# A change to a kernel

A Trainium2 kernel in raw Bass. Each change is traced through the code before it is run; then its result is given, and at the end why.

## The inputs

From the reference program:

~~~python
kernel_name = 'mk_recurrent_d2_jaxref_r8_1ba477'
~~~

The reference program's inputs, by name, type and shape:

~~~text
L0_attn_x: float32 [1, 2048, 256]
L0_attn_W_qkv: float32 [768, 256]
L0_attn_W_out: float32 [256, 256]
L0_ffn_weight: float32 [256, 256]
L0_ffn_bias: float32 [256]
L1_attn_qkv_w: float32 [768, 256]
L1_attn_qkv_b: float32 [768]
L1_attn_out_w: float32 [256, 256]
L1_attn_out_b: float32 [256]
L1_attn_alibi_slopes: float32 [16]
L1_ffn_gate_w: float32 [8, 256]
L1_ffn_gate_b: float32 [8]
L1_ffn_w1: float32 [8, 512, 256]
L1_ffn_b1: float32 [8, 512]
L1_ffn_w2: float32 [8, 256, 256]
L1_ffn_b2: float32 [8, 256]
~~~

## The kernel

This version passes the check below. Parts that the changes do not touch are left out, as marked.

~~~python
from contextlib import ExitStack
import concourse.bass as bass
from concourse import mybir
F32, F16, BF16 = mybir.dt.float32, mybir.dt.float16, mybir.dt.bfloat16
ALU = mybir.AluOpType
ACT = mybir.ActivationFunctionType
AX = mybir.AxisListType
P = 128
S, D = 2048, 256
H, HD = 16, 16
KK = D // P
NT = S // P
CH = 512
NC = S // CH
TC = CH // P
E, I = 8, 256
WS = 16.0
LN_EPS = 1e-5
L0_EPS = 1e-9
POS = 12
SPLITS = ((0, 0, 0, 1, 1, 2), (0, 1, 2, 0, 1, 0))
ROWS_A = POS + 6 * HD
ROWS_B = ROWS_A + 3
A_ORDER = (3, 0, 1, 2)
B_ORDER = (0, 3, 2, 1)
N_A = [TC * (a + 1) for a in A_ORDER]
N_B = [TC * (b + 1) for b in B_ORDER]
OFF_A = [sum(N_A[:s]) for s in range(NC)]
OFF_B = [sum(N_B[:s]) for s in range(NC)]
PER_HEAD = sum(N_A)
RING = 5
LAG = 3
STEPS = 16
UNITS = (((0, 0, 0, 0, 4, 2, 4, 6, 7), (1, 1, 0, 8, 12, 2, 12, 14, 15)),
         ((2, 0, 1, 1, 7, 1, 7, 9, 13),),
         ((3, 1, 1, 1, 7, 1, 7, 9, 13),),
         ())
FILLS = ((), ((0, 0, 0, 14, 15),), ((1, 0, 1, 14, 15),), ((2, 1, 0, 8, 9), (3, 1, 1, 12, 13)))
T_HEADS, T_RCP, T_NORM, T_MAXT, T_MAXC = 2, 3, 4, 6, 7
def share(n, t, steps):
    return range(min(n, n * t // steps), min(n, n * (t + 1) // steps))
def ds(start, size):
    return bass.ds(start, size)
def build(nc, x, w_qkv0, w_out0, w_ffn, b_ffn, w_qkv1, b_qk1, b_v1, w_out1, b_out1, slopes, pos_rows, pick,
          masks, ident, sel, gate_w, gate_b, w1, b1, w2, b2, out):
    ctx = ExitStack()
    with ctx:
        def sb(name, shape, dt=F32):
            return ctx.enter_context(nc.sbuf_tensor(name, shape, dt))
        def sem(name):
            return ctx.enter_context(nc.semaphore(name))
        XO = sb("XO", [P, NT, D])
        ACC = sb("ACC", [P, NT, D])
        XTH = sb("XTH", [P, KK, S], F16)
        XTL = sb("XTL", [P, KK, S], F16)
# ... lines 56 to 58 left out
        VV = sb("VV", [P, NT, D])
        OPS = sb("OPS", [P, 4, 2, S], BF16)
        PR = sb("PR", [P, RING, CH])
        YT = sb("YT", [P, 2, KK, CH])
        U = sb("U", [P, 2, CH])
        VS = sb("VS", [P, 2, NT, 32])
        STG = sb("STG", [P, 2048])
        WO1 = sb("WO1", [P, KK, D])
        POSR = sb("POSR", [POS, 2, S], BF16)
        PICK = sb("PICK", [POS, 2, 4])
        SLB = sb("SLB", [POS, H])
        SLR = sb("SLR", [POS, H])
        SLP = sb("SLP", [POS, 3, H], BF16)
        SCL = sb("SCL", [POS, 2, H])
        MASK = sb("MASK", [P, 3, P], BF16)
        IDN = sb("IDN", [P, P])
        SEL = sb("SEL", [P, HD + 1])
        MV = sb("MV", [P, NT, 2])
        BST = sb("BST", [P, TC, 6])
        RSTD = sb("RSTD", [P, NT])
        VEPS = sb("VEPS", [P, NT])
        HALF = sb("HALF", [P, NT])
        ONE1 = sb("ONE1", [1, 2, P])
        ONES = sb("ONES", [P, 1])
        ZERO = sb("ZERO", [P, P], BF16)
        NIL = sb("NIL", [P, 1])
        ONEB = sb("ONEB", [P, CH], BF16)
        BROW = sb("BROW", [1, 3, D])
        GBR = sb("GBR", [1, E])
        BQK = sb("BQK", [P, 4])
        CAR = sb("CAR", [P, 4, 1])
        TH = sb("TH", [P, 2, CH])
        GT = sb("GT", [P, 2, CH])
        PM = sb("PM", [P, 2, TC, NC])
        NM = sb("NM", [P, 2, TC])
        NR = sb("NR", [P, 2, 2, TC])
        NP = sb("NP", [P, 2, 3, TC], BF16)
        MT = sb("MT", [12, 2, P], BF16)
        RC = sb("RC", [P, 2, TC])
        GW = sb("GW", [P, KK, E])
        GWH = sb("GWH", [P, KK, E], F16)
        GWL = sb("GWL", [P, KK, E], F16)
        LG = sb("LG", [P, NT, E])
        TOP = sb("TOP", [P, 4, NT])
        WE = sb("WE", [P, NT, E])
        WES = sb("WES", [P, NT, E])
# ... lines 105 to 108 left out
        EX = ops32[:, 0:2048].rearrange("p (m n) -> p m n", m=4)
        RE = ops32[:, 2048:4096].rearrange("p (m n) -> p m n", m=4)
        PH = ops32[:, 4096:6144].rearrange("p (m n) -> p m n", m=4)
        KV = ops32[:, 6144:7168].rearrange("p (m n) -> p m n", m=2)
        KC = ops32[:, 7168:8192].rearrange("p (m n) -> p m n", m=2)
        pr32 = PR[:, :, :].rearrange("p r n -> p (r n)")
        NUM = pr32[:, 0:1024].rearrange("p (m n) -> p m n", m=2)
        DEN = pr32[:, 1024:2048].rearrange("p (m n) -> p m n", m=2)
        yt32 = YT[:, :, :, :].rearrange("p a b n -> p (a b n)")
        WQH = yt32[:, 0:768].bitcast(F16).rearrange("p (k n) -> p k n", k=KK)
        RT = yt32[:, 768:1280].rearrange("p (a t e) -> p a t e", a=4, t=NT)
        WQL = U[:, :, :].rearrange("p a n -> p (a n)")[:, 0:768].bitcast(F16).rearrange("p (k n) -> p k n", k=KK)
        WET = pr32[0:E, 0:S]
        B2 = pr32[0:E, S:S + D]
        TQ = pr32[:, 0:2 * CH].rearrange("p (m n) -> p m n", m=2)
        KVC = YT[:, 0]
        XN = ACC[:, 0:TC, :]
# ... lines 126 to 129 left out
        FH = vv32[:, 1536:1792].bitcast(F16).rearrange("p (k n) -> p k n", k=KK)
        FL = vv32[:, 1792:2048].bitcast(F16).rearrange("p (k n) -> p k n", k=KK)
        WO0 = vv32[:, 2048:2560].rearrange("p (k n) -> p k n", k=KK)
        WF = vv32[:, 2560:3072].rearrange("p (k n) -> p k n", k=KK)
        QF = vv32[:, 3072:3584].rearrange("p (k n) -> p k n", k=KK)
        NF = vv32[:, 3584:4096].rearrange("p (k n) -> p k n", k=KK)
        QV = ops32[:, 0:2048].rearrange("p (m n) -> p m n", m=4)
        QR = ops32[:, 2048:4096].rearrange("p (m n) -> p m n", m=4)
        QP = ops32[:, 4096:7168].bitcast(BF16).rearrange("p (m j n) -> p m j n", m=4, j=3)
        parts = nc.dram_tensor("qk_parts", (2, 3, D, S), BF16, kind="Internal").ap()
        x1_dram = nc.dram_tensor("x1_rows", (P, NT, D), F32, kind="Internal").ap()
        PS = [ctx.enter_context(nc.psum_tensor(f"bank{i}", [P, CH], F32)) for i in range(8)]
        MTP = PS[7][0:3 * TC, 256:256 + P // 2].bitcast(BF16)
# ... lines 143 to 170 left out
        scl, opa_rows, vs_ready, a_scored, a_reduced = (
            sem("scl"), sem("opa_rows"), sem("vs_ready"), sem("a_scored"), sem("a_reduced"))
        row_max, max_part, mt_ps, mt_copied, b_scored = (
            sem("row_max"), sem("max_part"), sem("mt_ps"), sem("mt_copied"), sem("b_scored"))
        b_exped, pv_done, u_ready, o_ps, o_rc = (
            sem("b_exped"), sem("pv_done"), sem("u_ready"), sem("o_ps"), sem("o_rc"))
        o_normed, up_ps, th_done, th1, glu_read = (
            sem("o_normed"), sem("up_ps"), sem("th_done"), sem("th1"), sem("glu_read"))
        y_ready, ye_ps, ye_added, carry, ot_ps = (
            sem("y_ready"), sem("ye_ps"), sem("ye_added"), sem("carry"), sem("ot_ps"))
# ... lines 181 to 187 left out
        mrow = [sem(f"mrow{s}") for s in range(NC)]
        x_in = [sem(f"x_in{c}") for c in range(NC)]
        block = ctx.enter_context(nc.Block())
        def wait(eng, semaphore, count):
            if not (isinstance(count, int) and count <= 0):
                eng.wait_ge(semaphore, count)
        def slots_of_loop(run, eng):
            def fresh(value, least):
                return eng.snap(eng.to_reg(value), min_val=least, max_val=H // 2 - 2 + least)
            run(0, 0, 0)
            with eng.Fori(0, H // 2 - 1) as i:
                for u in range(2):
                    for s in range(NC):
                        if (u, s) != (0, 0):
                            run(fresh(i, 0), u, s)
                run(fresh(i + 1, 1), 0, 0)
            for u in range(2):
                for s in range(NC):
                    if (u, s) != (0, 0):
                        run(H // 2 - 1, u, s)
        def prev_of(i, u, s):
            if s:
                return i, u, s - 1
            if u:
                return i, 0, NC - 1
            if isinstance(i, int) and i == 0:
                return None
            return i - 1, 1, NC - 1
        def finds_maxima(i, u):
            return not (isinstance(i, int) and 2 * i + u == H - 1)
        @block.sync
        def _(sp):
# ... lines 220 to 230 left out
            with sp.Fori(0, NC) as c:
                for m in range(4):
                    side, half = m // 2, m % 2
                    sp.wait_ge(qk_p2, 4 * c + m + 1)
                    sp.dma_start(parts[side, :, half * P:half * P + P, ds(c * CH, CH)].rearrange("j f t -> f j t"),
                                 QP[:, m, :, :]).then_inc(parts_out, 16)
            def load_a(h, par):
                for side in range(2):
                    row = POS
                    for part in SPLITS[side]:
                        sp.dma_start(OPS[row:row + HD, par, side, :],
                                     parts[side, part, ds(HD * h, HD), :]).then_inc(opa_in[par], 16)
                        row += HD
            def copy_b(h, par, times):
                sp.wait_ge(opa_in[par], 16 * 12 * times)
                sp.wait_ge(ones_rows, 2)
                sp.wait_ge(opa_rows, 2 * h + 2)
                sp.dma_start(OPS[0:ROWS_A, 2 + par, :, :], OPS[0:ROWS_A, par, :, :]).then_inc(opb_in[par], 16)
            def rows_out(par, s, k):
                sp.wait_ge(mt_copied, k)
                a = A_ORDER[s]
                sp.dma_start(OPS[ROWS_A:ROWS_B, 2 + par, 0, CH * a:CH * a + CH].rearrange("j (q t) -> j q t", q=TC),
                             MT[:, s % 2, :]).then_inc(mrow[s], 16)
            sp.wait_ge(parts_out, 16 * 16)
            load_a(0, 0)
# ... lines 256 to 259 left out
            def slot(i, u, s):
                h = 2 * i + u
                prev = prev_of(i, u, s)
                if prev and finds_maxima(*prev[:2]):
                    rows_out((prev[1] + 1) % 2, prev[2], NC + NC * (2 * prev[0] + prev[1]) + prev[2] + 1)
                if s == 1:
                    if not (isinstance(i, int) and h + 2 >= H):
                        load_a(h + 2, u)
                    if not (isinstance(i, int) and h + 1 >= H):
                        copy_b(h + 1, 1 - u, i + 1 + u)
            slots_of_loop(slot, sp)
            sp.wait_ge(a_scored, PER_HEAD * H)
            sp.wait_ge(x1_spill, 16 * NC)
            sp.dma_start(ops32[:, 0:4096], x1_dram.rearrange("p t d -> p (t d)")).then_inc(x1_in, 16)
# ... lines 274 to 279 left out
        def _(pool):
# ... lines 281 to 289 left out
            pool.memset(CAR[:, :, :], 0.0).then_inc(memset_done, 1)
            pool.memset(VS[:, :, :, HD + 1:32], 0.0).then_inc(memset_done, 1)
            pool.memset(VS[:, :, :, HD:HD + 1], 1.0).then_inc(memset_done, 1)
            def rstd(k, tiles):
                pool.wait_ge(var_eps, k)
                pool.tensor_tensor(RSTD[:, tiles], VEPS[:, tiles], HALF[:, 0:TC], ALU.pow).then_inc(rstd_done, 1)
# ... lines 296 to 298 left out
            def front(c):
                for m in range(2):
                    wait(pool, phi_q, 2 * c + m + 1)
                    wait(pool, scan_k, 2 * c + m + 1)
                    wait(pool, outT, 2 * c)
                    pool.tensor_tensor(DEN[:, m, :], PH[:, 2 + m, :], KC[:, m, :], ALU.mult).then_inc(nd, 1)
                    wait(pool, nd, 2 * c + m + 1)
                    pool.tensor_scalar(DEN[:, m, :], DEN[:, m, :], L0_EPS, None, ALU.add).then_inc(nd2, 1)
                    wait(pool, scan_kv, 2 * c + m + 1)
                    pool.tensor_tensor(NUM[:, m, :], PH[:, 2 + m, :], KVC[:, m, :], ALU.mult).then_inc(numden, 1)
            def back(c):
                for r in range(2):
                    wait(pool, gate_mid, 2 * c + r + 1)
                    xs = XO[:, ds(TC * c + 2 * r, 2), :].rearrange("p t d -> p (t d)")
                    pool.tensor_tensor(xs, xs, GT[:, r, :], ALU.add).then_inc(x1_add, 1)
                rstd(NC + c + 1, ds(TC * c, TC))
# ... lines 315 to 319 left out
            def fetch(e, half):
                pool.dma_start(STG[:, 1024 * half:1024 * half + 1024], w1[:, ds(1024 * e, 1024)])\
                    .then_inc(stage_in[half], 16)
            def split(e, half, turn):
                st = STG[:, 1024 * half:1024 * half + 1024]
                pool.wait_ge(stage_in[half], 16 * turn + 16)
                pool.tensor_scalar(st, st, WS, 0.0, ALU.mult, ALU.add).then_inc(w1h_done, 1)
                pool.wait_ge(w1h_done, 2 * e + 1)
                pool.tensor_copy(W1H[:, ds(1024 * e, 1024)], st).then_inc(w1h_done, 1)
                pool.wait_ge(w1h_done, 2 * e + 2)
                pool.tensor_tensor(W1L[:, ds(1024 * e, 1024)], st, W1H[:, ds(1024 * e, 1024)],
                                   ALU.subtract).then_inc(w1l_done, 1)
# ... lines 332 to 341 left out
            def rows(h, par):
                for side in range(2):
                    pool.tensor_tensor(OPS[0:POS, par, side, :], POSR[:, side, :],
                                       SCL[:, side, ds(h, 1)].broadcast_to([POS, S]), ALU.mult).then_inc(opa_rows, 1)
            def values(h, par):
                pool.tensor_copy(VS[:, par, :, 0:HD], VV[:, :, ds(HD * h, HD)]).then_inc(vs_ready, 1)
            nought = NIL[:, 0:1].broadcast_to([P, TC])
            def maxima(par, k):
                pool.wait_ge(row_max, k)
                pool.tensor_tensor(NP[:, par, 0, :], NM[:, par, :], nought, ALU.add).then_inc(max_part, 1)
                pool.wait_ge(max_part, 5 * k - 4)
                pool.tensor_tensor(NR[:, par, 0, :], NM[:, par, :], NP[:, par, 0, :], ALU.subtract).then_inc(max_part, 1)
                pool.wait_ge(max_part, 5 * k - 3)
                pool.tensor_tensor(NP[:, par, 1, :], NR[:, par, 0, :], nought, ALU.add).then_inc(max_part, 1)
                pool.wait_ge(max_part, 5 * k - 2)
                pool.tensor_tensor(NR[:, par, 1, :], NR[:, par, 0, :], NP[:, par, 1, :], ALU.subtract).then_inc(max_part, 1)
                pool.wait_ge(max_part, 5 * k - 1)
                pool.tensor_tensor(NP[:, par, 2, :], NR[:, par, 1, :], nought, ALU.add).then_inc(max_part, 1)
# ... lines 360 to 372 left out
            def slot(i, u, s):
                h = 2 * i + u
                for unit, _, _, _, _, _, _, _, _ in UNITS[s]:
                    m = NC * h + unit
                    pool.wait_ge(th_done, m + 1)
                    pool.tensor_tensor(TH[:, unit % 2, :], TH[:, unit % 2, :], ONES[:, 0:1].broadcast_to([P, CH]), ALU.add)\
                        .then_inc(th1, 1)
                if s == 1:
                    if not (isinstance(i, int) and h + 2 >= H):
                        rows(h + 2, u)
                    if not (isinstance(i, int) and h + 1 >= H):
                        values(h + 1, 1 - u)
                if finds_maxima(i, u):
                    maxima(s % 2, NC * (h + 1) + s + 1)
# ... lines 387 to 394 left out
        def _(act):
# ... lines 396 to 415 left out
            def high(c, k0):
                for k in range(KK):
                    wait(act, xt_ps, k0 + KK * c + k + 1)
                    act.activation(XTH[:, k, ds(CH * c, CH)], PS[k][:, :], ACT.Copy).then_inc(xth, 1)
            def front(c):
                high(c, 0)
                for n, (m, t) in enumerate(((0, 0), (1, 1), (2, 4), (3, 5))):
                    wait(act, proj, 6 * c + t + 1)
                    wait(act, phi_k if m < 2 else phi_q, 2 * c)
                    bank = PS[2 + t % 4]
                    act.activation(EX[:, m, :], bank[:, :], ACT.Exp, scale=1 / WS).then_inc(exps, 1)
                    act.activation(RE[:, m, :], bank[:, :], ACT.Relu, scale=1 / WS).then_inc(relus, 1)
            def back(c):
                for r in range(2):
                    wait(act, z_ps, 2 * c + r + 1)
                    act.activation(TH[:, r, :], PS[6][:, :], ACT.Tanh, scale=0.5).then_inc(gate_th, 1)
# ... lines 432 to 439 left out
            act.activation(WQH[:, :, :].rearrange("p k n -> p (k n)"), STG[:, 0:1536], ACT.Copy, scale=WS).then_inc(wq1h, 1)
            act.activation(GWH[:, :, :], GW[:, :, :], ACT.Copy, scale=WS).then_inc(wq1h, 1)
            act.wait_ge(phi_q, 2 * NC)
            act.wait_ge(scan_kv, 2 * NC)
            act.wait_ge(numden, 2 * NC)
            for c in range(NC):
                high(c, KK * NC)
                for m in range(4):
# ... lines 448 to 454 left out
                    wait(act, qk_v, 4 * c + m + 1)
                    act.activation(QP[:, m, 0, :], QV[:, m, :], ACT.Copy).then_inc(qk_p0, 1)
                for m in range(4):
                    wait(act, qk_r1, 4 * c + m + 1)
                    act.activation(QP[:, m, 1, :], QR[:, m, :], ACT.Copy).then_inc(qk_p1, 1)
                for r in range(2):
                    wait(act, v_ps, 2 * c + r + 1)
                    act.activation(VV[:, ds(TC * c + 2 * r, 2), :].rearrange("p t d -> p (t d)"), PS[6 + r][:, :],
                                   ACT.Copy, scale=1 / WS).then_inc(v_copied, 1)
            act.wait_ge(route, 1)
            act.activation(TOP[:, 3, :], TOP[:, 2, :], ACT.Exp).then_inc(expd, 1)
            for c in range(NC):
                act.wait_ge(wet_ps, c + 1)
                act.activation(WET[:, CH * c:CH * c + CH], PS[4 + c % 2][0:E, :], ACT.Copy).then_inc(wet_copied, 1)
            for r in range(NT // 2):
                act.wait_ge(b2_ps, r + 1)
                act.activation(ACC[:, 2 * r:2 * r + 2, :].rearrange("p t d -> p (t d)"), PS[4 + r % 2][:, :],
                               ACT.Copy).then_inc(acc_init, 1)
            def max_rows(par, k, dma):
                act.wait_ge(mt_ps, k)
                if dma is not None:
                    act.wait_ge(*dma)
                act.activation(MT[:, par, :], MTP, ACT.Copy).then_inc(mt_copied, 1)
            for s in range(NC):
                max_rows(s % 2, s + 1, (mrow[s - 2], 16) if s >= 2 else None)
            def slot(i, u, s):
                h = 2 * i + u
                n = NC * h + s
                prev = prev_of(i, u, s)
                for t in range(STEPS):
                    for k in share(N_B[s], t, STEPS - 2):
                        idx = PER_HEAD * h + OFF_B[s] + k
                        j = k
                        off = P * max(0, j - TC * B_ORDER[s])
                        act.wait_ge(b_scored, idx + 1)
                        if k >= RING:
                            act.wait_ge(pv_done, idx + 1 - RING)
                        act.activation(PR[:, (OFF_B[s] + k) % RING, off:CH], PS[2 + (OFF_B[s] + k) % 2][:, off:CH],
                                       ACT.Exp).then_inc(b_exped, 1)
                    for unit, f, _, _, _, _, t_tanh, _, _ in UNITS[s]:
                        if t == t_tanh:
                            m = NC * h + unit
                            act.wait_ge(up_ps, 2 * m + 1)
                            if not (isinstance(m, int) and m < 2):
                                act.wait_ge(glu_read, m - 1)
                            act.activation(TH[:, unit % 2, :], PS[5][:, :], ACT.Tanh, scale=0.851 / WS,
                                           bias=B1T[:, ds(i, 1), f:f + 1].rearrange("p a b -> p (a b)"))\
                                .then_inc(th_done, 1)
                    if t == T_MAXC and prev and finds_maxima(*prev[:2]):
                        ph, q = 2 * prev[0] + prev[1], prev[2]
                        sent = (mrow[q - 2], 16 * (ph + 2)) if q >= 2 else (mrow[q + 2], 16 * (ph + 1))
                        max_rows(q % 2, NC * (ph + 1) + q + 1, sent)
                act.wait_ge(pv_done, PER_HEAD * h + OFF_B[s] + N_B[s])
                act.activation(U[:, s % 2, :], PS[4][:, :], ACT.Copy).then_inc(u_ready, 1)
            slots_of_loop(slot, act)
            for q in range(NT // 4):
                for r in range(2):
                    if r == 0:
                        act.wait_ge(ye_added, NC * H)
                    wait(act, fin_a, 2 * q)
                    act.activation(TH[:, r, :], ACC[:, ds(4 * q + 2 * r, 2), :].rearrange("p t d -> p (t d)"), ACT.Tanh,
                                   scale=0.5).then_inc(fin_th, 1)
                    wait(act, ot_ps, 2 * q + r + 1)
                    wait(act, fin_ps, 2 * q)
                    act.activation(TQ[:, r, :], PS[r][:, :], ACT.Copy).then_inc(ot_copied, 1)
        @block.vector
        def _(dve):
            def norm_stats(c, k0):
                for t in range(TC):
                    dve.bn_stats(BST[:, t, :], XO[:, ds(TC * c + t, 1), :].rearrange("p a d -> p (a d)"))\
                        .then_inc(stats, 1)
                for t in range(TC):
                    dve.wait_ge(stats, 2 * TC * (k0 + c) + TC)
                    dve.bn_aggr(MV[:, ds(TC * c + t, 1), :].rearrange("p a d -> p (a d)"), BST[:, t, :]).then_inc(stats, 1)
                dve.wait_ge(stats, 2 * TC * (k0 + c) + 2 * TC)
                dve.tensor_scalar(VEPS[:, ds(TC * c, TC)], MV[:, ds(TC * c, TC), 1:2].rearrange("p a d -> p (a d)"),
                                  LN_EPS, None, ALU.add).then_inc(var_eps, 1)
            def norm_apply(c, k0):
                dve.wait_ge(rstd_done, k0 + c + 1)
                if not (isinstance(c, int) and k0 + c == 0):
                    dve.wait_ge(xt_ps, KK * (k0 + c))
                for t in range(TC):
                    dve.tensor_scalar(XN[:, t, :],
                                      XO[:, ds(TC * c + t, 1), :].rearrange("p a d -> p (a d)"),
                                      MV[:, ds(TC * c + t, 1), 0:1].rearrange("p a d -> p (a d)"),
                                      RSTD[:, ds(TC * c + t, 1)], ALU.subtract, ALU.mult).then_inc(xn, 1)
            def low(c, k0):
                for k in range(KK):
                    wait(dve, xth, k0 + KK * c + k + 1)
                    dve.tensor_tensor(XTL[:, k, ds(CH * c, CH)], PS[k][:, :], XTH[:, k, ds(CH * c, CH)],
                                      ALU.subtract).then_inc(xtl, 1)
# ... lines 546 to 677 left out
            def step(ins):
                ins.then_inc(rstep, 1)
                dve.wait_ge(rstep, step.n)
                step.n += 1
            step.n = 1
            dve.wait_ge(lg_copied, NC)
            RANK, TMP, FIRST, SECOND = RT[:, 0], RT[:, 1], RT[:, 2], RT[:, 3]
# ... lines 685 to 707 left out
            step(dve.tensor_tensor(SECOND, SECOND, TOP[:, 2, :].unsqueeze(2).broadcast_to([P, NT, E]), ALU.mult))
            step(dve.tensor_tensor(WE[:, :, :], FIRST, SECOND, ALU.add))
            dve.tensor_scalar(WES[:, :, :], WE[:, :, :], 0.5 / WS ** 2, None, ALU.mult).then_inc(we_done, 1)
            def reduce_a(h40, s, k):
                a = A_ORDER[s]
                xq, gg = k // (a + 1), k % (a + 1)
                width = CH if gg < a else P * (xq + 1)
                dve.wait_ge(a_scored, h40 + OFF_A[s] + k + 1)
                dve.tensor_reduce(PM[:, s % 2, xq, gg:gg + 1], PS[(OFF_A[s] + k) % 2][:, 0:width], AX.X, ALU.max)\
                    .then_inc(a_reduced, 1)
            def row_maxima(h40, s, k):
                a = A_ORDER[s]
                dve.wait_ge(a_reduced, h40 + OFF_A[s] + N_A[s])
                if not (isinstance(k, int) and k <= 2):
                    dve.wait_ge(mt_ps, k - 2)
                dve.tensor_reduce(NM[:, s % 2, :], PM[:, s % 2, :, 0:a + 1], AX.X, ALU.max, negate=True)\
                    .then_inc(row_max, 1)
            for s in range(NC):
                for k in range(N_A[s]):
                    reduce_a(0, s, k)
                row_maxima(0, s, s + 1)
            def heads_out(i, u, s, t):
                n = NC * (2 * i + u) + s
                o = PS[7][:, 0:TC * (HD + 1)].rearrange("p (q c) -> p q c", q=TC)
                if t == T_RCP:
                    dve.wait_ge(o_ps, n + 1)
                    dve.reciprocal(RC[:, s % 2, :], o[:, :, HD:HD + 1].rearrange("p q c -> p (q c)")).then_inc(o_rc, 1)
                else:
                    b = B_ORDER[s]
                    dve.wait_ge(o_rc, n + 1)
                    dve.tensor_tensor(XO[:, TC * b:TC * b + TC, ds(HD * (2 * i + u), HD)], o[:, :, 0:HD],
                                      RC[:, s % 2, :].unsqueeze(2).broadcast_to([P, TC, HD]), ALU.mult)\
                        .then_inc(o_normed, 1)
            def slot(i, u, s):
                h = 2 * i + u
                prev = prev_of(i, u, s)
                for t in range(STEPS):
                    if finds_maxima(i, u):
                        for k in share(N_A[s], t, STEPS):
                            reduce_a(PER_HEAD * (h + 1), s, k)
                    for unit, f, buf, _, _, _, _, t_gate, t_out in UNITS[s]:
                        m = NC * h + unit
                        if t == t_gate:
                            dve.wait_ge(th1, m + 1)
                            dve.scalar_tensor_tensor(GT[:, unit % 2, :], PS[5][:, :],
                                                     B1S[:, ds(i, 1), 0, f:f + 1].rearrange("p a b -> p (a b)"),
                                                     TH[:, unit % 2, :], ALU.add, ALU.mult).then_inc(glu_read, 1)
                        if t == t_out:
                            dve.wait_ge(up_ps, 2 * m + 2)
                            dve.wait_ge(glu_read, m + 1)
                            dve.scalar_tensor_tensor(YT[:, buf, f, :], PS[6][:, :],
                                                     B1S[:, ds(i, 1), 1, f:f + 1].rearrange("p a b -> p (a b)"),
                                                     GT[:, unit % 2, :], ALU.add, ALU.mult).then_inc(y_ready, 1)
                    for fill, buf, pair, _, t_add in FILLS[s]:
                        if t == t_add:
                            dve.wait_ge(ye_ps, NC * h + fill + 1)
                            for q in range(2):
                                tile = TC * (2 * u + buf) + 2 * pair + q
                                add = dve.scalar_tensor_tensor(
                                    ACC[:, tile, :], PS[7][:, D * q:D * q + D], WES[:, tile, ds(i, 1)],
                                    ACC[:, tile, :], ALU.mult, ALU.add)
                            add.then_inc(ye_added, 1)
                    if t in (T_RCP, T_NORM) and prev:
                        heads_out(*prev, t)
                if finds_maxima(i, u):
                    row_maxima(PER_HEAD * (h + 1), s, NC * (h + 1) + s + 1)
# ... lines 774 to 776 left out
            for t in (T_RCP, T_NORM):
                heads_out(H // 2 - 1, 1, NC - 1, t)
            dve.wait_ge(ye_added, NC * H)
            for q in range(NT // 4):
                for r in range(2):
# ... lines 782 to 791 left out
        def _(pe):
            mm = pe.matmul
            def transposes(c, k0):
                pe.wait_ge(xn, TC * (k0 + c) + TC)
                for k in range(KK):
                    for t in range(TC):
                        last = pe.transpose(PS[k][:, P * t:P * t + P],
                                            XN[:, t, P * k:P * k + P],
                                            IDN[:, :])
                    last.then_inc(xt_ps, 1)
            def pairs(out, weight, data, weight_first, last=True, first=True):
                for k in range(KK):
                    for j, (wp, dp) in enumerate(((0, 0), (1, 0), (0, 1))):
                        w, d = weight[wp](k), data[dp](k)
                        done = mm(out, w if weight_first else d, d if weight_first else w,
                                  start=first and k == 0 and j == 0, stop=last and k == KK - 1 and j == 2)
                return done
            def x_cols(c):
                return [lambda k: XTH[:, k, ds(CH * c, CH)], lambda k: XTL[:, k, ds(CH * c, CH)]]
            def x_tile(c, t):
                return [lambda k: XTH[:, k, ds(CH * c + P * t, P)], lambda k: XTL[:, k, ds(CH * c + P * t, P)]]
# ... lines 813 to 896 left out
                    last = mm(PS[4 + r % 2][:, D * q:D * q + D], WET[:, P * tile:P * tile + P], B2[:, :],
                              start=True, stop=True)
                last.then_inc(b2_ps, 1)
            def score_a(h40, par, s, k):
                a = A_ORDER[s]
                xq, gg = k // (a + 1), k % (a + 1)
                width = CH if gg < a else P * (xq + 1)
                idx = h40 + OFF_A[s] + k
                if not (isinstance(idx, int) and idx < 2):
                    pe.wait_ge(a_reduced, idx - 1)
                bank = PS[(OFF_A[s] + k) % 2]
                last = mm(bank[:, 0:width], OPS[0:ROWS_A, par, 0, P * (TC * a + xq):P * (TC * a + xq) + P],
                          OPS[0:ROWS_A, par, 1, CH * gg:CH * gg + width], start=True, stop=gg < a)
                if gg == a:
                    last = mm(bank[:, P * xq:P * xq + P], MASK[:, 0, :], MASK[:, 2, :], start=False, stop=True)
                last.then_inc(a_scored, 1)
            def turn_maxima(par, k):
                pe.wait_ge(max_part, 5 * k)
                pe.transpose(MTP, NP[:, par, :, :].rearrange("p j q -> p (j q)"), MASK[:, 2, :]).then_inc(mt_ps, 1)
            pe.wait_ge(cast_in, 32)
            pe.wait_ge(opa_in[0], 16 * 12)
            pe.wait_ge(opa_rows, 2)
            for s in range(NC):
                for k in range(N_A[s]):
                    score_a(0, 0, s, k)
                if s:
                    if s >= 2:
                        pe.wait_ge(mt_copied, s - 1)
                    turn_maxima((s - 1) % 2, s)
            pe.wait_ge(mt_copied, NC - 1)
            turn_maxima((NC - 1) % 2, NC)
            def score_b(h, u, s, k):
                b = B_ORDER[s]
                off = P * max(0, k - TC * b)
                idx = PER_HEAD * h + OFF_B[s] + k
                if not (isinstance(idx, int) and idx < 2):
                    pe.wait_ge(b_exped, idx - 1)
                if k == 0:
                    pe.wait_ge(mrow[A_ORDER.index(b)], 16 * h + 16)
                bank = PS[2 + (OFF_B[s] + k) % 2]
                last = mm(bank[:, off:CH], OPS[0:ROWS_B, 2 + u, 1, P * k:P * k + P],
                          OPS[0:ROWS_B, 2 + u, 0, CH * b + off:CH * b + CH], start=True, stop=k < TC * b)
                if k >= TC * b:
                    last = mm(bank[:, off:off + P], MASK[:, 1, :], MASK[:, 2, :], start=False, stop=True)
                last.then_inc(b_scored, 1)
            def value(h, u, s, k):
                b = B_ORDER[s]
                off = P * max(0, k - TC * b)
                idx = PER_HEAD * h + OFF_B[s] + k
                if k == 0:
                    if not (isinstance(idx, int) and idx == 0):
                        pe.wait_ge(u_ready, NC * h + s)
                    if b == 0:
                        mm(PS[4][:, :], ZERO[:, :], ONEB[:, :], start=True, stop=True, skip_group_check=True)
                pe.wait_ge(b_exped, idx + 1)
                quad = 32 * (k % TC)
                mm(PS[4][quad:quad + 32, off:CH], VS[:, u, k, :], PR[:, (OFF_B[s] + k) % RING, off:CH],
                   start=b > 0 and k < TC, stop=k >= TC * b, skip_group_check=True, tile_position=(0, quad))\
                    .then_inc(pv_done, 1)
            def heads_out(s):
                for q in range(TC):
                    last = mm(PS[7][:, (HD + 1) * q:(HD + 1) * q + HD + 1], U[:, s % 2, P * q:P * q + P], SEL[:, :],
                              start=True, stop=True)
                last.then_inc(o_ps, 1)
            def slot(i, u, s):
# ... lines 962 to 968 left out
                    pe.wait_ge(vs_ready, h + 1)
                    pe.wait_ge(w1l_done, i + 1)
                for t in range(STEPS):
                    aa = share(N_A[s], t, STEPS) if finds_maxima(i, u) else range(0)
                    bb = share(N_B[s], t, STEPS - 2)
                    for n in range(max(len(aa), len(bb))):
                        if n < len(aa):
                            score_a(PER_HEAD * (h + 1), 1 - u, s, aa[n])
                        if n < len(bb):
                            score_b(h, u, s, bb[n])
                            if bb[n] >= LAG:
                                value(h, u, s, bb[n] - LAG)
                    if t == STEPS - 2:
                        for k in range(N_B[s] - LAG, N_B[s] - 1):
                            value(h, u, s, k)
                    if t == STEPS - 1:
                        value(h, u, s, N_B[s] - 1)
                    if t == T_HEADS and prev:
                        n = NC * h + s
                        pe.wait_ge(u_ready, n)
                        if FILLS[prev[2]]:
                            pe.wait_ge(ye_added, NC * (2 * prev[0] + prev[1]) + FILLS[prev[2]][-1][0] + 1)
                        heads_out(prev[2])
                    if t == T_MAXT and prev and finds_maxima(*prev[:2]):
                        pe.wait_ge(o_normed, NC * h + s)
                        turn_maxima(prev[2] % 2, NC * (2 * prev[0] + prev[1] + 1) + prev[2] + 1)
                    for unit, f, _, t_g, t_l, rate, _, _, _ in UNITS[s]:
                        m = NC * h + unit
                        for part, start in ((0, t_g), (1, t_l)):
                            for j in range(max(0, rate * (t - start)), max(0, min(6, rate * (t - start + 1)))):
                                if j == 0 and not (isinstance(m, int) and m == 0):
                                    pe.wait_ge(y_ready if part else glu_read, m)
                                k, (wp, dp) = j // 3, ((0, 0), (1, 0), (0, 1))[j % 3]
                                col = ((part * 2 + f) * KK + k) * P
# ... lines 1003 to 1007 left out
                    for fill, buf, pair, t_f, _ in FILLS[s]:
                        if t == t_f:
                            pe.wait_ge(y_ready, NC * h + 2 * buf + 2)
                            if prev and finds_maxima(*prev[:2]):
                                pe.wait_ge(mt_copied, NC * (2 * prev[0] + prev[1] + 1) + prev[2] + 1)
                            pe.wait_ge(o_normed, NC * h + s)
                            if fill == 3:
                                pe.wait_ge(ye_added, NC * h + 3)
                            for q in range(2):
                                for f in range(KK):
# ... lines 1018 to 1023 left out
            pe.wait_ge(w2_in, 16)
            pe.wait_ge(mt_copied, NC)
            slots_of_loop(slot, pe)
            pe.wait_ge(u_ready, NC * H)
            pe.wait_ge(ye_added, NC * H)
            heads_out(NC - 1)
            pe.wait_ge(o_normed, NC * H)
            for n in range(NT // 2):
                r, q = n % 2, n // 2
                pe.wait_ge(ot_copied, max(0, n - 1))
                for k in range(KK):
                    for t in range(2):
# ... lines 1036 to 1047 left out
def _rows(w):
    import numpy as np
    return np.ascontiguousarray(w.reshape(w.shape[0] // P, P, *w.shape[1:]).swapaxes(0, 1))
# ... lines 1051 to 1070 left out
    return pos_rows.astype(np.float32), pick, masks.astype(np.float32), np.eye(P, dtype=np.float32), sel
def kernel(L0_attn_x, L0_attn_W_qkv, L0_attn_W_out, L0_ffn_weight, L0_ffn_bias, L1_attn_qkv_w, L1_attn_qkv_b,
# ... lines 1073 to 1092 left out
    for name, v in arrays.items():
        v = np.ascontiguousarray(v)
        feed["in_" + name] = v
        ins[name] = nc.dram_tensor("in_" + name, v.shape, mybir.dt.from_np(v.dtype), kind="ExternalInput").ap()
    out = nc.dram_tensor("out_rows", (1, S, D), F32, kind="ExternalOutput").ap()
# ... lines 1098 to 1100 left out
~~~

## The check

Each version is built for the chip and then run in the instruction-level simulator with its race detector on. The run must end, and the outputs must be finite and agree with the reference within bounds. A version can fail by a data race, a semaphore race, a deadlock, NaN or inf, wrong values, a read of memory that it has not written, or a refusal by the build. The simulator fills memory that was never written with NaN and refuses most reads of bytes that still belong to an earlier tile.

## Change 1, to the kernel above

~~~diff
--- before.py
+++ after.py
@@ -21,13 +21,11 @@
 SPLITS = ((0, 0, 0, 1, 1, 2), (0, 1, 2, 0, 1, 0))
 ROWS_A = POS + 6 * HD
 ROWS_B = ROWS_A + 3
-A_ORDER = (3, 0, 1, 2)
-B_ORDER = (0, 3, 2, 1)
-N_A = [TC * (a + 1) for a in A_ORDER]
-N_B = [TC * (b + 1) for b in B_ORDER]
-OFF_A = [sum(N_A[:s]) for s in range(NC)]
-OFF_B = [sum(N_B[:s]) for s in range(NC)]
-PER_HEAD = sum(N_A)
+ORDER = (0, 3, 1, 2)
+TILES = [TC * (a + 1) for a in ORDER]
+OFF = [sum(TILES[:s]) for s in range(NC)]
+PER_HEAD = sum(TILES)
+PER_SLOT = PER_HEAD // NC
 RING = 5
 LAG = 3
 STEPS = 16
@@ -35,10 +33,22 @@
          ((2, 0, 1, 1, 7, 1, 7, 9, 13),),
          ((3, 1, 1, 1, 7, 1, 7, 9, 13),),
          ())
-FILLS = ((), ((0, 0, 0, 14, 15),), ((1, 0, 1, 14, 15),), ((2, 1, 0, 8, 9), (3, 1, 1, 12, 13)))
-T_HEADS, T_RCP, T_NORM, T_MAXT, T_MAXC = 2, 3, 4, 6, 7
+FILLS = ((), ((0, 0, 0, 14, 15),), ((1, 0, 1, 14, 15),), ((2, 1, 0, 11, 12), (3, 1, 1, 14, 15)))
+T_MAXT, T_MAXC, T_HEADS, T_RCP, T_NORM = 5, 6, 7, 8, 9
 def share(n, t, steps):
     return range(min(n, n * t // steps), min(n, n * (t + 1) // steps))
+def tiles_at(s, t, steps=STEPS):
+    return [PER_SLOT * s + k for k in share(PER_SLOT, t, steps)]
+def steps_b(s):
+    return STEPS - 2 if s == NC - 1 else STEPS
+def values_after(tile):
+    n = tile - LAG
+    if n < 0 or n in OFF[1:]:
+        return []
+    return [n - 1, n] if n - 1 in OFF[1:] else [n]
+def place(n):
+    c = max(c for c in range(NC) if OFF[c] <= n)
+    return c, n - OFF[c]
 def ds(start, size):
     return bass.ds(start, size)
 def build(nc, x, w_qkv0, w_out0, w_ffn, b_ffn, w_qkv1, b_qk1, b_v1, w_out1, b_out1, slopes, pos_rows, pick,
@@ -248,7 +258,7 @@
                 sp.dma_start(OPS[0:ROWS_A, 2 + par, :, :], OPS[0:ROWS_A, par, :, :]).then_inc(opb_in[par], 16)
             def rows_out(par, s, k):
                 sp.wait_ge(mt_copied, k)
-                a = A_ORDER[s]
+                a = ORDER[s]
                 sp.dma_start(OPS[ROWS_A:ROWS_B, 2 + par, 0, CH * a:CH * a + CH].rearrange("j (q t) -> j q t", q=TC),
                              MT[:, s % 2, :]).then_inc(mrow[s], 16)
             sp.wait_ge(parts_out, 16 * 16)
@@ -477,20 +487,24 @@
                 act.activation(MT[:, par, :], MTP, ACT.Copy).then_inc(mt_copied, 1)
             for s in range(NC):
                 max_rows(s % 2, s + 1, (mrow[s - 2], 16) if s >= 2 else None)
+            def chunk_out(h, c):
+                act.wait_ge(pv_done, PER_HEAD * h + OFF[c] + TILES[c])
+                act.activation(U[:, c % 2, :], PS[4][:, :], ACT.Copy).then_inc(u_ready, 1)
             def slot(i, u, s):
                 h = 2 * i + u
-                n = NC * h + s
                 prev = prev_of(i, u, s)
                 for t in range(STEPS):
-                    for k in share(N_B[s], t, STEPS - 2):
-                        idx = PER_HEAD * h + OFF_B[s] + k
-                        j = k
-                        off = P * max(0, j - TC * B_ORDER[s])
+                    for tile in tiles_at(s, t, steps_b(s)):
+                        c, k = place(tile)
+                        idx = PER_HEAD * h + tile
+                        off = P * max(0, k - TC * ORDER[c])
                         act.wait_ge(b_scored, idx + 1)
-                        if k >= RING:
+                        if tile >= RING:
                             act.wait_ge(pv_done, idx + 1 - RING)
-                        act.activation(PR[:, (OFF_B[s] + k) % RING, off:CH], PS[2 + (OFF_B[s] + k) % 2][:, off:CH],
+                        act.activation(PR[:, tile % RING, off:CH], PS[2 + tile % 2][:, off:CH],
                                        ACT.Exp).then_inc(b_exped, 1)
+                        if tile - LAG + 1 in OFF[1:]:
+                            chunk_out(h, OFF.index(tile - LAG + 1) - 1)
                     for unit, f, _, _, _, _, t_tanh, _, _ in UNITS[s]:
                         if t == t_tanh:
                             m = NC * h + unit
@@ -504,8 +518,8 @@
                         ph, q = 2 * prev[0] + prev[1], prev[2]
                         sent = (mrow[q - 2], 16 * (ph + 2)) if q >= 2 else (mrow[q + 2], 16 * (ph + 1))
                         max_rows(q % 2, NC * (ph + 1) + q + 1, sent)
-                act.wait_ge(pv_done, PER_HEAD * h + OFF_B[s] + N_B[s])
-                act.activation(U[:, s % 2, :], PS[4][:, :], ACT.Copy).then_inc(u_ready, 1)
+                if s == NC - 1:
+                    chunk_out(h, s)
             slots_of_loop(slot, act)
             for q in range(NT // 4):
                 for r in range(2):
@@ -708,23 +722,24 @@
             step(dve.tensor_tensor(SECOND, SECOND, TOP[:, 2, :].unsqueeze(2).broadcast_to([P, NT, E]), ALU.mult))
             step(dve.tensor_tensor(WE[:, :, :], FIRST, SECOND, ALU.add))
             dve.tensor_scalar(WES[:, :, :], WE[:, :, :], 0.5 / WS ** 2, None, ALU.mult).then_inc(we_done, 1)
-            def reduce_a(h40, s, k):
-                a = A_ORDER[s]
+            def reduce_a(h40, tile):
+                c, k = place(tile)
+                a = ORDER[c]
                 xq, gg = k // (a + 1), k % (a + 1)
                 width = CH if gg < a else P * (xq + 1)
-                dve.wait_ge(a_scored, h40 + OFF_A[s] + k + 1)
-                dve.tensor_reduce(PM[:, s % 2, xq, gg:gg + 1], PS[(OFF_A[s] + k) % 2][:, 0:width], AX.X, ALU.max)\
+                dve.wait_ge(a_scored, h40 + tile + 1)
+                dve.tensor_reduce(PM[:, c % 2, xq, gg:gg + 1], PS[tile % 2][:, 0:width], AX.X, ALU.max)\
                     .then_inc(a_reduced, 1)
             def row_maxima(h40, s, k):
-                a = A_ORDER[s]
-                dve.wait_ge(a_reduced, h40 + OFF_A[s] + N_A[s])
+                a = ORDER[s]
+                dve.wait_ge(a_reduced, h40 + OFF[s] + TILES[s])
                 if not (isinstance(k, int) and k <= 2):
                     dve.wait_ge(mt_ps, k - 2)
                 dve.tensor_reduce(NM[:, s % 2, :], PM[:, s % 2, :, 0:a + 1], AX.X, ALU.max, negate=True)\
                     .then_inc(row_max, 1)
             for s in range(NC):
-                for k in range(N_A[s]):
-                    reduce_a(0, s, k)
+                for k in range(TILES[s]):
+                    reduce_a(0, OFF[s] + k)
                 row_maxima(0, s, s + 1)
             def heads_out(i, u, s, t):
                 n = NC * (2 * i + u) + s
@@ -733,7 +748,7 @@
                     dve.wait_ge(o_ps, n + 1)
                     dve.reciprocal(RC[:, s % 2, :], o[:, :, HD:HD + 1].rearrange("p q c -> p (q c)")).then_inc(o_rc, 1)
                 else:
-                    b = B_ORDER[s]
+                    b = ORDER[s]
                     dve.wait_ge(o_rc, n + 1)
                     dve.tensor_tensor(XO[:, TC * b:TC * b + TC, ds(HD * (2 * i + u), HD)], o[:, :, 0:HD],
                                       RC[:, s % 2, :].unsqueeze(2).broadcast_to([P, TC, HD]), ALU.mult)\
@@ -743,8 +758,8 @@
                 prev = prev_of(i, u, s)
                 for t in range(STEPS):
                     if finds_maxima(i, u):
-                        for k in share(N_A[s], t, STEPS):
-                            reduce_a(PER_HEAD * (h + 1), s, k)
+                        for tile in tiles_at(s, t):
+                            reduce_a(PER_HEAD * (h + 1), tile)
                     for unit, f, buf, _, _, _, _, t_gate, t_out in UNITS[s]:
                         m = NC * h + unit
                         if t == t_gate:
@@ -897,14 +912,15 @@
                     last = mm(PS[4 + r % 2][:, D * q:D * q + D], WET[:, P * tile:P * tile + P], B2[:, :],
                               start=True, stop=True)
                 last.then_inc(b2_ps, 1)
-            def score_a(h40, par, s, k):
-                a = A_ORDER[s]
+            def score_a(h40, par, tile):
+                c, k = place(tile)
+                a = ORDER[c]
                 xq, gg = k // (a + 1), k % (a + 1)
                 width = CH if gg < a else P * (xq + 1)
-                idx = h40 + OFF_A[s] + k
+                idx = h40 + tile
                 if not (isinstance(idx, int) and idx < 2):
                     pe.wait_ge(a_reduced, idx - 1)
-                bank = PS[(OFF_A[s] + k) % 2]
+                bank = PS[tile % 2]
                 last = mm(bank[:, 0:width], OPS[0:ROWS_A, par, 0, P * (TC * a + xq):P * (TC * a + xq) + P],
                           OPS[0:ROWS_A, par, 1, CH * gg:CH * gg + width], start=True, stop=gg < a)
                 if gg == a:
@@ -917,40 +933,42 @@
             pe.wait_ge(opa_in[0], 16 * 12)
             pe.wait_ge(opa_rows, 2)
             for s in range(NC):
-                for k in range(N_A[s]):
-                    score_a(0, 0, s, k)
+                for k in range(TILES[s]):
+                    score_a(0, 0, OFF[s] + k)
                 if s:
                     if s >= 2:
                         pe.wait_ge(mt_copied, s - 1)
                     turn_maxima((s - 1) % 2, s)
             pe.wait_ge(mt_copied, NC - 1)
             turn_maxima((NC - 1) % 2, NC)
-            def score_b(h, u, s, k):
-                b = B_ORDER[s]
+            def score_b(h, u, tile):
+                c, k = place(tile)
+                b = ORDER[c]
                 off = P * max(0, k - TC * b)
-                idx = PER_HEAD * h + OFF_B[s] + k
+                idx = PER_HEAD * h + tile
                 if not (isinstance(idx, int) and idx < 2):
                     pe.wait_ge(b_exped, idx - 1)
                 if k == 0:
-                    pe.wait_ge(mrow[A_ORDER.index(b)], 16 * h + 16)
-                bank = PS[2 + (OFF_B[s] + k) % 2]
+                    pe.wait_ge(mrow[c], 16 * h + 16)
+                bank = PS[2 + tile % 2]
                 last = mm(bank[:, off:CH], OPS[0:ROWS_B, 2 + u, 1, P * k:P * k + P],
                           OPS[0:ROWS_B, 2 + u, 0, CH * b + off:CH * b + CH], start=True, stop=k < TC * b)
                 if k >= TC * b:
                     last = mm(bank[:, off:off + P], MASK[:, 1, :], MASK[:, 2, :], start=False, stop=True)
                 last.then_inc(b_scored, 1)
-            def value(h, u, s, k):
-                b = B_ORDER[s]
+            def value(h, u, tile):
+                c, k = place(tile)
+                b = ORDER[c]
                 off = P * max(0, k - TC * b)
-                idx = PER_HEAD * h + OFF_B[s] + k
+                idx = PER_HEAD * h + tile
                 if k == 0:
                     if not (isinstance(idx, int) and idx == 0):
-                        pe.wait_ge(u_ready, NC * h + s)
+                        pe.wait_ge(u_ready, NC * h + c)
                     if b == 0:
                         mm(PS[4][:, :], ZERO[:, :], ONEB[:, :], start=True, stop=True, skip_group_check=True)
                 pe.wait_ge(b_exped, idx + 1)
                 quad = 32 * (k % TC)
-                mm(PS[4][quad:quad + 32, off:CH], VS[:, u, k, :], PR[:, (OFF_B[s] + k) % RING, off:CH],
+                mm(PS[4][quad:quad + 32, off:CH], VS[:, u, k, :], PR[:, tile % RING, off:CH],
                    start=b > 0 and k < TC, stop=k >= TC * b, skip_group_check=True, tile_position=(0, quad))\
                     .then_inc(pv_done, 1)
             def heads_out(s):
@@ -969,29 +987,31 @@
                     pe.wait_ge(vs_ready, h + 1)
                     pe.wait_ge(w1l_done, i + 1)
                 for t in range(STEPS):
-                    aa = share(N_A[s], t, STEPS) if finds_maxima(i, u) else range(0)
-                    bb = share(N_B[s], t, STEPS - 2)
-                    for n in range(max(len(aa), len(bb))):
-                        if n < len(aa):
-                            score_a(PER_HEAD * (h + 1), 1 - u, s, aa[n])
-                        if n < len(bb):
-                            score_b(h, u, s, bb[n])
-                            if bb[n] >= LAG:
-                                value(h, u, s, bb[n] - LAG)
-                    if t == STEPS - 2:
-                        for k in range(N_B[s] - LAG, N_B[s] - 1):
-                            value(h, u, s, k)
-                    if t == STEPS - 1:
-                        value(h, u, s, N_B[s] - 1)
+                    if finds_maxima(i, u):
+                        for tile in tiles_at(s, t):
+                            score_a(PER_HEAD * (h + 1), 1 - u, tile)
+                    for tile in tiles_at(s, t, steps_b(s)):
+                        score_b(h, u, tile)
+                        for n in values_after(tile):
+                            value(h, u, n)
+                    if s == NC - 1 and t == STEPS - 2:
+                        for k in range(PER_HEAD - LAG, PER_HEAD - 1):
+                            value(h, u, k)
+                    if s == NC - 1 and t == STEPS - 1:
+                        value(h, u, PER_HEAD - 1)
+                    if t == T_MAXT and prev and finds_maxima(*prev[:2]):
+                        if FILLS[prev[2]]:
+                            pe.wait_ge(ye_added, NC * (2 * prev[0] + prev[1]) + FILLS[prev[2]][-1][0] + 1)
+                        wait(pe, o_normed, NC * h + s - 1)
+                        turn_maxima(prev[2] % 2, NC * (2 * prev[0] + prev[1] + 1) + prev[2] + 1)
                     if t == T_HEADS and prev:
                         n = NC * h + s
                         pe.wait_ge(u_ready, n)
                         if FILLS[prev[2]]:
                             pe.wait_ge(ye_added, NC * (2 * prev[0] + prev[1]) + FILLS[prev[2]][-1][0] + 1)
+                        if finds_maxima(*prev[:2]):
+                            pe.wait_ge(mt_copied, NC * (2 * prev[0] + prev[1] + 1) + prev[2] + 1)
                         heads_out(prev[2])
-                    if t == T_MAXT and prev and finds_maxima(*prev[:2]):
-                        pe.wait_ge(o_normed, NC * h + s)
-                        turn_maxima(prev[2] % 2, NC * (2 * prev[0] + prev[1] + 1) + prev[2] + 1)
                     for unit, f, _, t_g, t_l, rate, _, _, _ in UNITS[s]:
                         m = NC * h + unit
                         for part, start in ((0, t_g), (1, t_l)):
~~~

### Trace

1. The diff, hunk by hunk.
 - Constants: one `ORDER = (0, 3, 1, 2)` gives TILES 4, 16, 8, 12, OFF 0, 4, 20, 28, PER_HEAD 40 and PER_SLOT 10. FILLS of slot 3 move to steps 11/12 and 14/15. The T_ order becomes MAXT 5, MAXC 6, HEADS 7, RCP 8, NORM 9. New helpers are `tiles_at`, `steps_b`, `values_after` and `place`.
 - SP: `rows_out` uses ORDER (OPS rows 108 to 110, MT, mrow).
 - ACT: exps go by tile (PR, PS[2], PS[3], b_exped). `chunk_out` copies PS[4] to U in mid-slot.
 - DVE: `reduce_a`, `row_maxima` and `heads_out` are re-indexed (PM, PS[0], PS[1], PS[7]).
 - PE: `score_a`, `score_b` and `value` go by tile. The order of `turn_maxima` and `heads_out` on PS[7] is swapped, with new waits.

2. Shares. `tiles_at(s, t)` over 16 steps gives one tile at t = 1, 3, 4, 6, 7, 9, 11, 12, 14, 15. With 14 steps (slot 3, B side) tiles 30 to 39 fall at t = 1, 2, 4, 5, 6, 8, 9, 11, 12, 13, and `min(n, ...)` leaves t = 14 and 15 empty. Slots cover tiles 0-9, 10-19, 20-29 and 30-39. PE and ACT both use `steps_b(s)`; DVE and PE both use 16 for A. The lists agree.

3. Is every value issued once and in order? `values_after` returns nothing at tile 7 (n = 4), 23 (n = 20) and 31 (n = 28), then [4, 5] at 8, [20, 21] at 24 and [28, 29] at 32. Tile 39 gives 36. Slot 3 adds 37 and 38 at t = 14 and 39 at t = 15. That makes 40 `pv_done` increments per head, in tile order.

4. Can `chunk_out` and the first value of the next chunk block each other? ACT calls it after tile 6, 22 or 30, for chunks 0, 1 and 2, waiting `pv_done` for 4, 20 or 28 tiles. PE issues value 3 right after score 6, value 19 after 22 and value 27 after 30. These need only exps up to 3, 19 and 27. PE scores 7 and 8 wait for exps 5 and 6, both before ACT's `chunk_out`. Then value 4 waits `u_ready, NC * h + c` = 4h+1, which that `chunk_out` raises. Exp 9 waits for value 4, issued after score 8. No cycle.

5. PS[4] between chunks: the first value of chunk c, and the zero matmul for b = 0, wait for the U copy of chunk c-1. Chunk 0 waits 4h, the fourth copy of the preceding head. For b > 0, tiles k = 0 to 3 start each 32-row quadrant at off 0, which the Trainium skill's zero region (bank by quadrants written) permits. No ACT read meets a PE write.

6. PR reuse. ACT's guard is now `if tile >= RING`. For tiles 0 to 4 of a new head, `chunk_out(h, 3)` at the end of slot 3 waited for all 40 values, so the ring is empty. Tile 5 waits for value 0, tile 20 for value 15. The index `tile % RING` matches on PE.

7. U reuse. Chunk 2 writes U[0] in slot 3 t = 1; chunk 0 was read by `heads_out` in slot 1 t = 7. Chunk 1 writes U[1] in slot 2 t = 4; chunk 3 of the preceding head was read in slot 0 t = 7. Chunk 0 writes at slot 0 t = 11, after the slot 3 read of chunk 2. Each write follows a `pv_done` from a matmul later on PE, and the Trainium skill has matmuls complete in program order. The reads are over.

8. `heads_out` in slot s wants `u_ready` 4h+s. Chunk 0 is copied in slot 0, chunk 1 in slot 2 at t = 4, chunk 2 in slot 3 at t = 1 and chunk 3 at the slot's end. All precede t = 7.

9. PM is the place where chunks now straddle slots. Tiles 4 to 9 write PM[1] in slot 0, and tiles 28 and 29 write it in slot 2. Could they overwrite maxima not yet reduced? `row_maxima` of chunk 1 ends slot 1, and that of chunk 3 ends slot 3, earlier on DVE. There is a semaphore chain too: row_max, max_part, `turn_maxima` at t = 5, then `a_scored` of tile 28 at t = 14, or of tile 4 at t = 7. Chunk 2 enters PM[0] at slot 2, two slots after chunk 0. At each slot's end chunk s is complete: 4, 20, 28, 40 tiles against 10, 20, 30, 40 reduced.

10. PS[7] is shared by the transposed maxima, the heads and the fills. At t = 5 PE waits `ye_added` for the preceding slot's last fill and `wait(pe, o_normed, NC * h + s - 1)`. `o_normed` reaches n in slot n, so n-1 means the preceding slot's heads are read out. In slot (0, 0, 1) the count is 0 and the wait is met at once; no heads precede. At t = 7 the added `mt_copied` wait puts ACT's read before the heads. DVE reads them at 8 and 9. Fills at 11 or later wait `o_normed, NC * h + s` and `mt_copied`. Thus ACT, DVE and PE never share the bank unordered, as the Trainium skill's collision rule demands.

11. Does that order deadlock? PE at t = 5 needs max_part of the preceding slot, so DVE's slot end and Pool's `maxima`; these need only PE work of that slot. ACT's `max_rows` at t = 6 needs `mt_ps`, and an mrow sent two chunks ago. PE at t = 7 then proceeds. Fill 2 at t = 11 needs `y_ready` 4h+4, given in slot 2 t = 13; fill 3 at t = 14 needs `ye_added` 4h+3, given by DVE at t = 12. Every wait looks back.

12. Maximum rows. For head h+1, chunk c is sent in slot (h, c+1), and chunk 3 in slot (h+1, 0). `score_b` first needs chunks 0 and 1 in slot 0 and chunks 2 and 3 in slot 2 (tiles 20 and 28). It waits `mrow[c], 16 * h + 16`, where the prologue gives 16 for head 0. The next increment of mrow[c] falls in slot c+1 of that same head, or slot 0 of the next for c = 3: later than its wait each time. The two ACT `sent` waits keep their chunk indices, so no other increment can meet the wait.

13. SP's overwrites in slot 1 (`load_a`, `copy_b`) follow the `mt_copied` of slot 1, hence PE work of head h after all score_b of head h-1. Pool's `values` and `rows` follow `th_done` of slot 1. Both remain behind the last readers. The `opb_in` and `opa_in` waits of PE fall in left-out lines of `slot`.

14. Prologue: `score_a(0, 0, OFF[s] + k)` and `reduce_a(0, OFF[s] + k)` both walk tiles 0 to 39, so bank `tile % 2` agrees. The outputs go to `b = ORDER[s]` on DVE and the same b in `value`, so rows and chunks match. Uses of removed names in left-out lines cannot be judged.

15. Weighing: no printed line yields a fault. The riskiest new access is the PS[7] transpose moved before the heads; it closes on `wait(pe, o_normed, NC * h + s - 1)` with the `ye_added` wait, and the heads on the `mt_copied` wait. Next is the straddling PM write, closed by the `turn_maxima` at t = 5. The forecast is that the version passes, with the residual risk in left-out lines.

Verdict before the run: it passes the check (chance of passing: 87 in 100).

### Result

The version passed the check.

## Why change 1 passed

A near version failed with a data race:

~~~text
PsumBankConflict: PSUM bank conflict (core 0): Activation READ(bank7) and the earlier PE WRITE(bank7) both use PSUM bank 7, partitions 0-31, and nothing orders them: the earlier instruction is PE instruction #856 and engine Activation is only synchronized with PE instructions through #847.
Prior Instruction I-5414 :  PE Matmult out=[dt.float32@bank7_set+51:[[512, 128], [1, 17]]] in=[dt.float32@SEL_set:[[17, 128], [1, 17]], dt.float32@U_set+384:[[1024, 128], [1, 128]]] start_tensor_calc=True stop_tensor_calc=True tile_size=(128, 128) tile_position=(0, 0)  update:S[o_ps]++1
[cut]
~~~

From that version to this one:

~~~diff
--- before.py
+++ after.py
@@ -1003,4 +1003,5 @@
                         if FILLS[prev[2]]:
                             pe.wait_ge(ye_added, NC * (2 * prev[0] + prev[1]) + FILLS[prev[2]][-1][0] + 1)
+                        wait(pe, o_normed, NC * h + s - 1)
                         turn_maxima(prev[2] % 2, NC * (2 * prev[0] + prev[1] + 1) + prev[2] + 1)
                     if t == T_HEADS and prev:
@@ -1009,4 +1010,6 @@
                         if FILLS[prev[2]]:
                             pe.wait_ge(ye_added, NC * (2 * prev[0] + prev[1]) + FILLS[prev[2]][-1][0] + 1)
+                        if finds_maxima(*prev[:2]):
+                            pe.wait_ge(mt_copied, NC * (2 * prev[0] + prev[1] + 1) + prev[2] + 1)
                         heads_out(prev[2])
                     for unit, f, _, t_g, t_l, rate, _, _, _ in UNITS[s]:
~~~

PS[7] could most easily have broken. `T_MAXT, T_MAXC, T_HEADS` are now 5, 6, 7, so PE turns the maxima, ACT copies `MTP` out, and PE then writes other columns of the same bank with `heads_out`. PE's `pe.wait_ge(mt_copied, NC * (2 * prev[0] + prev[1] + 1) + prev[2] + 1)` before `heads_out(prev[2])` holds the heads until ACT's read is over.

The near version lacked that wait. Its message names an ACT read of bank 7 against PE instruction #856, a matmul from `SEL` into `bank7_set+51`, which is `heads_out` with q = 3. ACT was ordered only through #847. That is likely the `score_b` of step 6, later on PE than the transpose, for which ACT's `Exp` waits on `b_scored` just before `max_rows`. So nothing ordered the read with the heads.

In the kernel before the change, heads came at step 2 and ACT's copy at step 7, and the next slot's heads waited `u_ready`, raised by ACT at the end of the slot, after `max_rows`. After the change `u_ready` 4h+s is raised before step 6 of slot s, so it no longer covers that copy.

The deciding rule comes from the message: two engines on one PSUM bank and the same partitions need an order. The Trainium skill's PSUM page agrees, and says the chip raises an error instead of arbitrating.

The trace in hindsight. The forecast was right. Step 10 decided it: "the added `mt_copied` wait puts ACT's read before the heads" is the very order whose absence the near version's message reports. 

The order of the `chunk_out` copies in step 7 was recounted: slot 0 t = 11, slot 2 t = 4, slot 3 t = 1. It is also why `u_ready` cannot replace the added wait, a point the trace did not state. The pass settles for the simulator the doubts left by steps 13 and 14, which rested on left-out lines: the `opa_in` and `opb_in` waits and any leftover use of removed names.

To carry over. When a change swaps the order of two users of one PSUM bank, or raises a semaphore earlier in the loop, check which engine's read the old wait covered by coming later on that engine's queue, and whether a wait still covers that read.
